# A change to a kernel

A Trainium2 kernel in raw Bass. Each change is traced through the code before it is run; then its result is given, and at the end why.

## The inputs

From the reference program:

~~~python
kernel_name = 'mk_xattn_ffn_d1_seqx_r4_4ec89c'
~~~

The reference program's inputs, by name, type and shape:

~~~text
x: float32 [16, 128, 256]
ctx_1024: float32 [16, 128, 256]
L0_xattn_q_w: float32 [256, 256]
L0_xattn_k_w: float32 [256, 256]
L0_xattn_norm_w: float32 [256]
L0_xattn_gate_w: float32 [256, 256]
L0_xattn_gate_b: float32 [256]
L0_ffn_combine_weights: float32 [2048, 8]
L0_ffn_top_idx: int32 [512, 8]
L0_ffn_W1: float32 [8, 256, 1024]
L0_ffn_b1: float32 [8, 1024]
L0_ffn_W2: float32 [8, 1024, 256]
L0_ffn_b2: float32 [8, 256]
~~~

## The kernel

This version passes the check below.

~~~python
import concourse.bass as bass
from concourse import mybir
from contextlib import ExitStack
def build_xattn_moe(nc, x_in, ctx_in, q_w, k_w, norm_w, gate_w, gate_b, comb_w, top_idx, W1, b1, W2, b2, out):
    F32, F32R, BF16, I32, U32 = (mybir.dt.float32, mybir.dt.float32r, mybir.dt.bfloat16,
                                 mybir.dt.int32, mybir.dt.uint32)
    ALU, ACT = mybir.AluOpType, mybir.ActivationFunctionType
    ds = bass.ds
    P = 128
    NB, S, H = x_in.shape
    N = NB * S
    KH = H // P
    NPAIR = NB // 2
    SCALE = float(H) ** -0.5
    C, NE = top_idx.shape
    FF = W1.shape[2]
    NF = FF // P
    NT = C // P
    ROW = H + NE
    LN_EPS, RMS_EPS = 1e-5, 1e-6
    PIECE = 512
    W1C = KH * FF
    WC = W1C + NF * H
    NCH = 4
    CH = WC // NCH
    DUP = 1024.0
    SKIP = 4096.0
    MASKED = -1e30
    ctx = ExitStack()
    with ctx:
        def sb(name, shape, dt=F32):
            return ctx.enter_context(nc.sbuf_tensor(name, shape, dt))
        def sem(name):
            return ctx.enter_context(nc.semaphore(name))
        rows_dram = nc.dram_tensor("token_rows", [N, ROW], F32, kind="Internal").ap()
        ident = sb("ident", [P, P])
        causal = sb("causal", [P, 2 * S])
        norm_w_bc = sb("norm_w_bc", [P, 2 * H])
        norm_wT = sb("norm_wT", [P, KH])
        gate_b_bc = sb("gate_b_bc", [P, H])
        Mqk = sb("Mqk", [P, KH, H])
        gateT = sb("gateT", [P, KH, H])
        bias_rows = sb("bias_rows", [NE * NF, P])
        biasT = sb("biasT", [P, NE * NF])
        wts = sb("wts", [P, 3, KH, H])
        x_all = sb("x_all", [P, NB * H])
        idx_all = sb("idx_all", [P, NT, NE], I32)
        idx_f = sb("idx_f", [P, NT * NE])
        idx_rows = sb("idx_rows", [P, C * NE], I32)
        x3 = x_all[:, :].rearrange("p (b h) -> p b h", h=H)
        bn6 = sb("bn6", [P, NB, 6])
        mv = sb("mv", [P, NB, 2])
        pow_in = sb("pow_in", [P, 2, NB])
        pow_out = sb("pow_out", [P, 2, NB])
        half_neg = sb("half_neg", [P, 2, NB])
        rms_t = sb("rms_t", [P, NB])
        rms = sb("rms", [P, NB])
        h = sb("h", [P, 2, 2, H])
        hn_cnat = sb("hn_cnat", [P, 2, 2 * 2 * H])
        normed = sb("normed", [P, 2, 2, H])
        hn = hn_cnat[:, 0, :].rearrange("p (s b h) -> p s b h", s=2, b=2)
        cnat = hn_cnat[:, 1, :].rearrange("p (s b h) -> p s b h", s=2, b=2)
        keysT = sb("keysT", [P, 2, KH, 2 * S])
        hnT = sb("hnT", [P, 2, KH, 2 * S])
        qT = sb("qT", [P, KH, 2 * S])
        probs = sb("probs", [P, 2, 2 * S])
        probsT = sb("probsT", [P, 2, 2, S])
        gate_t = sb("gate_t", [P, 2 * H])
        diff = sb("diff", [P, 2, H])
        x_plus_h = sb("x_plus_h", [P, 2, 2 * H])
        x2 = sb("x2", [P, 2, 2, H])
        xn2 = sb("xn2", [P, 2, 2, H])
        mx = sb("mx", [P, 2])
        neg_mx = sb("neg_mx", [P, 2])
        rsum = sb("rsum", [P, 2])
        rinv = sb("rinv", [P, 2])
        bn6b = sb("bn6b", [P, 2, 6])
        mv2 = sb("mv2", [P, 2, 2, 2])
        var_eps = sb("var_eps", [P, 2, 2])
        rstd2 = sb("rstd2", [P, 2, 2])
        shift2 = sb("shift2", [P, 2, 2])
        w_raw = sb("w_raw", [P, WC])
        w_hi = sb("w_hi", [P, 2, WC], F32R)
        w_lo = sb("w_lo", [P, 2, WC], F32R)
        x_hi = sb("x_hi", [P, 2, KH, C], F32R)
        x_lo = sb("x_lo", [P, 2, KH, C], F32R)
        g_hi = sb("g_hi", [P, 2, C], F32R)
        g_lo = sb("g_lo", [P, 2, C], F32R)
        seen = sb("seen", [P, NT, C], BF16)
        junk = sb("junk", [P, C], BF16)
        total = sb("total", [P, NT])
        factor = sb("factor", [P, NT])
        skip_f = sb("skip_f", [P, NT])
        gidx = sb("gidx", [P, 2, NT], I32)
        sidx = sb("sidx", [P, NT], I32)
        xg = x_all[:, 0:2 * NT * ROW].rearrange("p (s t r) -> p s t r", s=2, t=NT)
        accg = x_all[:, 2 * NT * ROW:2 * NT * ROW + NT * H].rearrange("p (t h) -> p t h", h=H)
        b2_bc = hn_cnat[:, :, :].rearrange("p a c -> p (a c)")
        g32 = keysT[:, :, :, :].rearrange("p f k c -> p f (k c)")
        newrow = h[:, :, :, :].rearrange("p s b h -> p (s b) h")
        banks = [ctx.enter_context(nc.psum_tensor(f"bank{i}", [P, 512], F32)) for i in range(8)]
        ps_hnT = banks[0][:, :].rearrange("p (k b t) -> p k b t", k=KH, b=2)
        ps_cT = banks[1][:, :].rearrange("p (k b t) -> p k b t", k=KH, b=2)
        ps_q = banks[2][:, :].rearrange("p (k t) -> p k t", k=KH)
        ps_log = [banks[3][:, 0:2 * S], banks[4][:, 0:2 * S]]
        ps_gate = banks[5][:, :].rearrange("p (b t) -> p b t", b=2)
        ps_pT = banks[6][:, :].rearrange("p (b j s) -> p b j s", b=2, j=2)
        ps_pv = banks[7][:, :].rearrange("p (b t) -> p b t", b=2)
        ps_up = banks[0:2]
        ps_xT = banks[2:4]
        ps_down = [b[:, 0:H] for b in banks[4:8]]
        x_in_s = [sem(f"x_loaded{g}") for g in range(4)]
        c_in_s = [sem(f"ctx_loaded{s}") for s in range(2)]
        wts_in = sem("qk_weights_loaded")
        gatew_in = sem("gate_weight_loaded")
        bc_in = sem("broadcasts_loaded")
        bias_in = sem("bias_loaded")
        b2_in = sem("b2_loaded")
        idx_in = sem("idx_loaded")
        idxrows_in = sem("idx_rows_loaded")
        comb_in = sem("combine_copied")
        w_in = [sem(f"w_chunk_loaded{c}") for c in range(NCH)]
        consts = sem("pool_constants")
        ident_rdy = sem("ident_ready")
        setup_mm = sem("setup_products")
        setup_ev = sem("setup_evacuated")
        idx_rdy = sem("idx_float_ready")
        st_x = sem("x_stats")
        pow_rdy = sem("x_pow_done")
        x_steps = sem("x_stats_steps")
        h_rdy = sem("h_ready")
        hn_rdy = sem("hn_ready")
        n_rdy = sem("normed_ready")
        hnT_mm = sem("hn_transposed")
        cT_mm = sem("context_transposed")
        hnT_ev = sem("hnT_ready")
        nT_ev = sem("normedT_ready")
        cT_ev = sem("contextT_ready")
        q_mm = sem("query_product")
        q_ev = sem("qT_ready")
        log_mm = sem("logits_product")
        log_rdy = sem("masked_logits_max")
        neg_rdy = sem("neg_max_ready")
        exp_rdy = sem("exp_done")
        pT_mm = sem("probs_transposed")
        pT_ev = sem("probsT_ready")
        gate_mm = sem("gate_product")
        gate_rdy = sem("gate_logit_ready")
        tanh_rdy = sem("tanh_done")
        pv_mm = sem("values_product")
        ri_rdy = sem("inverse_sum_ready")
        diff_rdy = sem("diff_ready")
        mix_rdy = sem("mixed_ready")
        xh_rdy = sem("x_plus_h_ready")
        x2_rdy = sem("x2_ready")
        st2 = sem("x2_stats")
        ve_rdy = sem("x2_var_eps_ready")
        rstd_rdy = sem("x2_rstd_ready")
        shift_rdy = sem("x2_shift_ready")
        xn_rdy = sem("xn2_ready")
        x2_out = [sem(f"x2_stored{s}") for s in range(2)]
        xn_out = [sem(f"xn2_stored{s}") for s in range(2)]
        whi_rdy = sem("w_hi_ready")
        wlo_rdy = sem("w_lo_ready")
        gidx_rdy = sem("gather_idx_ready")
        xg_in = [sem(f"rows_gathered{s}") for s in range(2)]
        acc_in = sem("sums_gathered")
        scat = sem("sums_scattered")
        xT_mm = sem("rows_transposed")
        xhi_rdy = sem("x_hi_ready")
        xlo_rdy = sem("x_lo_ready")
        up_mm = sem("up_product")
        g_rdy = sem("gelu_done")
        glo_rdy = sem("g_lo_ready")
        out_mm = sem("expert_output")
        accb_rdy = sem("bias_added_to_sums")
        new_rdy = sem("new_sums_ready")
        tot_rdy = sem("slot_totals")
        skip_rdy = sem("skip_ready")
        fac_rdy = sem("factor_ready")
        sidx_rdy = sem("scatter_idx_ready")
        waits_taken = sem("waits_taken")
        block = ctx.enter_context(nc.Block())
        def take_waits(eng):
            eng.sem_inc(waits_taken, 1)
        def each_item(eng, body):
            body(0, 0, 0)
            with eng.Fori(0, 3) as i:
                body(2 * i + 1, 1, i)
                body(2 * i + 2, 0, i + 1)
            body(7, 1, 3)
        def is_first(item):
            return isinstance(item, int) and item == 0
        def is_last(item):
            return isinstance(item, int) and item == 7
        def w_chunk(e, c):
            if c < KH:
                return W1[ds(e, 1), c * P:(c + 1) * P, :].rearrange("e p f -> p (e f)")
            t = NF // (NCH - KH)
            return W2[ds(e, 1), (c - KH) * t * P:(c - KH + 1) * t * P, :].rearrange("e (f p) d -> p (e f) d", p=P)
        def w_chunk_dst(c):
            dst = w_raw[:, c * CH:(c + 1) * CH]
            return dst if c < KH else dst.rearrange("p (f d) -> p f d", d=H)
        @block.sync
        def _(sp):
            x_v = x_in.rearrange("b s h -> s b h")
            c_v = ctx_in.rearrange("b s h -> s b h")
            def row_broadcast(dst, vec):
                n = vec.shape[0]
                return sp.dma_start(dst, vec.rearrange("(a h) -> a h", a=1).broadcast_to([P, n]))
            def load_x(g, b0, b1_):
                sp.dma_start(x3[:, b0:b1_, :], x_v[:, b0:b1_, :]).then_inc(x_in_s[g], 16)
            def load_ctx(p):
                sp.dma_start(cnat[:, p % 2, :, :], c_v[:, 2 * p:2 * p + 2, :]).then_inc(c_in_s[p % 2], 16)
            def load_weight(n, w, loaded):
                sp.dma_start(wts[:, n, :, :], w.rearrange("(k p) h -> p k h", p=P)).then_inc(loaded, 16)
            load_x(0, 0, 2)
            load_weight(0, q_w, wts_in)
            load_weight(1, k_w, wts_in)
            load_x(1, 2, 4)
            for n in range(2):
                row_broadcast(norm_w_bc[:, n * H:(n + 1) * H], norm_w).then_inc(bc_in, 16)
            sp.dma_start(norm_wT[:, :], norm_w.rearrange("(k p) -> p k", p=P), allow_slow_non_contiguous=True)\
                .then_inc(bc_in, 16)
            load_ctx(0)
            load_weight(2, gate_w, gatew_in)
            row_broadcast(gate_b_bc[:, :], gate_b).then_inc(bc_in, 16)
            load_x(2, 4, 10)
            load_ctx(1)
            load_x(3, 10, NB)
            for c in range(NCH):
                sp.dma_start(w_chunk_dst(c), w_chunk(0, c)).then_inc(w_in[c], 16)
            sp.dma_start(bias_rows[:, :], b1.rearrange("e (f p) -> (e f) p", p=P)).then_inc(bias_in, 16)
            sp.dma_start(idx_all[:, :, :], top_idx.rearrange("(p t) e -> p t e", t=NT)).then_inc(idx_in, 16)
            sp.dma_start(rows_dram[:, H:ROW], comb_w).then_inc(comb_in, 16)
            out_v = out.rearrange("b s h -> s b h")
            rows_v = rows_dram.rearrange("(b s) r -> s b r", s=S)
            for p in range(1, NPAIR + 1):
                if p + 1 < NPAIR:
                    sp.wait_ge(pv_mm, p)
                    load_ctx(p + 1)
                r = p - 1
                sp.wait_ge(x2_rdy, r + 1)
                sp.dma_start(out_v[:, 2 * r:2 * r + 2, :], x2[:, r % 2, :, :]).then_inc(x2_out[r % 2], 16)
                sp.wait_ge(xn_rdy, 2 * r + 2)
                sp.dma_start(rows_v[:, 2 * r:2 * r + 2, 0:H], xn2[:, r % 2, :, :]).then_inc(xn_out[r % 2], 16)
                if p == 1:
                    row_broadcast(idx_rows[:, :], top_idx.rearrange("c e -> (c e)")).then_inc(idxrows_in, 16)
                if r % 2 == 1:
                    sp.wait_ge(wlo_rdy, r + 1)
                    sp.dma_start(w_chunk_dst(r // 2), w_chunk(1, r // 2)).then_inc(w_in[r // 2], 16)
            sp.wait_ge(pv_mm, NPAIR)
            row_broadcast(b2_bc, b2.rearrange("e h -> (e h)")).then_inc(b2_in, 16)
            with sp.Fori(2, NE) as e:
                for c in range(NCH):
                    sp.wait_ge(wlo_rdy, 8 * e - 8 + 2 * c + 2)
                    sp.dma_start(w_chunk_dst(c), w_chunk(e, c)).then_inc(w_in[c], 16)
        @block.gpsimd
        def _(pool):
            g = nc.gpsimd
            g.memset(ident[:, :], 0.0).then_inc(consts, 1)
            g.memset(half_neg[:, :, :], -0.5).then_inc(consts, 1)
            g.memset(causal[:, :], 0.0).then_inc(consts, 1)
            g.memset(seen[:, :, :], 1.0).then_inc(consts, 1)
            pool.wait_ge(consts, 4)
            g.affine_select(out=ident[:, :], in_=ident[:, :], compare_op=ALU.not_equal, fill=1.0, base=0,
                            pattern=[[-1, P]], channel_multiplier=1).then_inc(ident_rdy, 1)
            g.affine_select(out=causal[:, 0:S], in_=causal[:, 0:S], compare_op=ALU.is_ge, fill=MASKED, base=0,
                            pattern=[[-1, S]], channel_multiplier=1).then_inc(ident_rdy, 1)
            def x_powers(b0, b1_, n):
                pool.wait_ge(st_x, n)
                g.tensor_tensor(pow_out[:, :, b0:b1_], pow_in[:, :, b0:b1_], half_neg[:, :, b0:b1_], ALU.pow)\
                    .then_inc(pow_rdy, 1)
            def normed_rows(p, s):
                pool.wait_ge(hn_rdy, 2 * p + 2)
                g.tensor_tensor(normed[:, s, :, :].rearrange("p b h -> p (b h)"),
                                hn[:, s, :, :].rearrange("p b h -> p (b h)"), norm_w_bc[:, :], ALU.mult)\
                    .then_inc(n_rdy, 1)
            x_powers(0, 2, 1)
            x_powers(2, 4, 2)
            pool.wait_ge(bc_in, 64)
            normed_rows(0, 0)
            x_powers(4, NB, 3)
            for t in range(NT):
                g.affine_select(out=seen[:, t, :], in_=seen[:, t, :], compare_op=ALU.is_ge, fill=DUP, base=-t,
                                pattern=[[1, C]], channel_multiplier=-NT).then_inc(consts, 1)
            def rstd(r, s):
                pool.wait_ge(ve_rdy, r + 1)
                g.tensor_tensor(rstd2[:, s, :], var_eps[:, s, :], half_neg[:, 0, 0:2], ALU.pow).then_inc(rstd_rdy, 1)
            def attention(p, s, use):
                pool.wait_ge(h_rdy, 2 * p + 2)
                g.tensor_tensor(x_plus_h[:, s, :], x_all[:, ds(p * (2 * H), 2 * H)],
                                h[:, s, :, :].rearrange("p b h -> p (b h)"), ALU.add).then_inc(xh_rdy, 1)
                if not is_last(p):
                    normed_rows(p + 1, 1 - s)
                if not is_first(p):
                    rstd(p - 1, 1 - s)
            each_item(pool, attention)
            rstd(7, 1)
            idx = bass.IndirectOffsetOnAxis
            flat = out.rearrange("b s h -> (b s) h")
            def gather_rows(s):
                take_waits(pool)
                for t in range(NT):
                    g.indirect_dma_start(xg[:, s, t, :], None, rows_dram, idx(gidx[:, s, t:t + 1].bitcast(U32), 0))\
                        .then_inc(xg_in[s], 16)
            def gather_sums(s):
                take_waits(pool)
                for t in range(NT):
                    g.indirect_dma_start(accg[:, t, :], None, flat, idx(gidx[:, s, t:t + 1].bitcast(U32), 0))\
                        .then_inc(acc_in, 16)
            def scatter_sums(e):
                for t in range(NT):
                    pool.wait_ge(new_rdy, NT * e + t + 1)
                    take_waits(pool)
                    g.indirect_dma_start(flat, idx(sidx[:, t:t + 1].bitcast(U32), 0), newrow[:, t, :], None,
                                         bounds_check=N - 1, oob_is_err=False).then_inc(scat, 16)
            pool.wait_ge(comb_in, 16)
            for s in range(2):
                pool.wait_ge(xn_out[s], 16 * (NPAIR // 2) + 16)
                pool.wait_ge(x2_out[s], 16 * (NPAIR // 2) + 16)
            pool.wait_ge(gidx_rdy, 1)
            gather_rows(0)
            def expert(e, s, use):
                if not is_last(e):
                    pool.wait_ge(gidx_rdy, e + 2)
                    gather_rows(1 - s)
                if not is_first(e):
                    scatter_sums(e - 1)
                    pool.wait_ge(scat, 16 * NT * e)
                gather_sums(s)
            each_item(pool, expert)
            scatter_sums(7)
            pool.wait_ge(scat, 16 * NT * NE)
        @block.scalar
        def _(act):
            a = nc.scalar
            for s in range(2):
                act.sem_inc(x2_out[s], 16)
                act.sem_inc(xn_out[s], 16)
            act.wait_ge(setup_mm, 1)
            a.copy(Mqk[:, 0, :], ps_log[0]).then_inc(setup_ev, 1)
            a.copy(Mqk[:, 1, :], ps_log[1]).then_inc(setup_ev, 1)
            def normed_transposed(p):
                act.wait_ge(hnT_mm, p + 1)
                for k in range(KH):
                    a.activation(keysT[:, :, k, 0:S], ps_hnT[:, k, :, :], ACT.Copy, scale=norm_wT[:, k:k + 1])\
                        .then_inc(nT_ev, 1)
            def hn_transposed(p, s):
                a.copy(hnT[:, s, :, :], ps_hnT.rearrange("p k b t -> p k (b t)")).then_inc(hnT_ev, 1)
            def query(p):
                act.wait_ge(q_mm, p + 1)
                a.copy(qT[:, :, :], ps_q).then_inc(q_ev, 1)
            def context_transposed(p):
                act.wait_ge(cT_mm, p + 1)
                a.copy(keysT[:, :, :, S:2 * S].rearrange("p b k t -> p k b t"), ps_cT).then_inc(cT_ev, 1)
            act.wait_ge(bc_in, 64)
            normed_transposed(0)
            hn_transposed(0, 0)
            query(0)
            context_transposed(0)
            act.wait_ge(setup_mm, 2)
            a.copy(gateT[:, :, :], ps_gate).then_inc(setup_ev, 1)
            for c in range(NCH):
                act.wait_ge(w_in[c], 16)
            def normalised_x2(r, s, use):
                act.wait_ge(xn_out[s], 16 * use + 16)
                act.wait_ge(shift_rdy, r + 1)
                for b in range(2):
                    a.activation(xn2[:, s, b, :], x2[:, s, b, :], ACT.Identity, bias=shift2[:, s, b:b + 1],
                                 scale=rstd2[:, s, b:b + 1]).then_inc(xn_rdy, 1)
            def attention(p, s, use):
                for b in range(2):
                    act.wait_ge(neg_rdy, 2 * p + b + 1)
                    a.activation(probs[:, b, :], probs[:, b, :], ACT.Exp, bias=neg_mx[:, b:b + 1], scale=SCALE,
                                 accum_out=rsum[:, b:b + 1]).then_inc(exp_rdy, 1)
                if not is_last(p):
                    normed_transposed(p + 1)
                    hn_transposed(p + 1, 1 - s)
                act.wait_ge(pT_mm, p + 1)
                a.copy(probsT[:, :, :, :], ps_pT).then_inc(pT_ev, 1)
                if not is_last(p):
                    query(p + 1)
                    context_transposed(p + 1)
                act.wait_ge(gate_rdy, 2 * p + 2)
                a.activation(gate_t[:, :], gate_t[:, :], ACT.Tanh, scale=0.5).then_inc(tanh_rdy, 1)
                col = ds(p * PIECE, PIECE)
                a.copy(w_hi[:, 0, col], w_raw[:, col]).then_inc(whi_rdy, 1)
                if not is_first(p):
                    normalised_x2(p - 1, 1 - s, use if s == 1 else use - 1)
            each_item(act, attention)
            normalised_x2(7, 1, 3)
            act.wait_ge(setup_mm, 3)
            a.copy(biasT[:, :], banks[0][:, 0:NE * NF]).then_inc(setup_ev, 1)
            def x_hi_part(e, s):
                for k in range(KH):
                    act.wait_ge(xT_mm, KH * e + k + 1)
                    a.copy(x_hi[:, s, k, :], ps_xT[k][:, :]).then_inc(xhi_rdy, 1)
            x_hi_part(0, 0)
            def expert(e, s, use):
                for f in range(NF):
                    act.wait_ge(up_mm, NF * e + f + 1)
                    bias = biasT[:, ds(e * NF + f, 1)]
                    a.activation(g32[:, f % 2, :], ps_up[f % 2][:, :], ACT.Gelu_apprx_tanh, bias=bias)
                    a.activation(g_hi[:, f % 2, :], ps_up[f % 2][:, :], ACT.Gelu_apprx_tanh, bias=bias)\
                        .then_inc(g_rdy, 1)
                    if not is_last(e):
                        if f % 2 == 0:
                            act.wait_ge(w_in[f // 2], 16 * e + 32)
                        col = slice(f * PIECE, (f + 1) * PIECE)
                        a.copy(w_hi[:, 1 - s, col], w_raw[:, col]).then_inc(whi_rdy, 1)
                        if f == 4:
                            x_hi_part(e + 1, 1 - s)
            each_item(act, expert)
        @block.vector
        def _(dve):
            v = nc.vector
            steps = [0]
            def x_stats(b0, b1_, group):
                dve.wait_ge(x_in_s[group], 16)
                for b in range(b0, b1_):
                    v.bn_stats(bn6[:, b, :], x3[:, b, :]).then_inc(x_steps, 1)
                steps[0] += b1_ - b0
                dve.wait_ge(x_steps, steps[0])
                for b in range(b0, b1_):
                    v.bn_aggr(mv[:, b, :], bn6[:, b, :]).then_inc(x_steps, 1)
                steps[0] += b1_ - b0
            def x_variances(b0, b1_):
                dve.wait_ge(x_steps, steps[0])
                v.tensor_scalar(pow_in[:, 0, b0:b1_], mv[:, b0:b1_, 1], LN_EPS, None, ALU.add)
                v.tensor_scalar(pow_in[:, 1, b0:b1_], mv[:, b0:b1_, 1], 1.0 + RMS_EPS, LN_EPS * RMS_EPS,
                                ALU.mult, ALU.add).then_inc(st_x, 1)
            def x_rms(b0, b1_, n):
                dve.wait_ge(pow_rdy, n)
                v.tensor_tensor(rms_t[:, b0:b1_], pow_in[:, 1, b0:b1_], pow_out[:, 1, b0:b1_], ALU.mult)\
                    .then_inc(x_steps, 1)
                steps[0] += 1
                dve.wait_ge(x_steps, steps[0])
                v.tensor_tensor(rms[:, b0:b1_], rms_t[:, b0:b1_], pow_out[:, 0, b0:b1_], ALU.mult)\
                    .then_inc(x_steps, 1)
                steps[0] += 1
            mvf = mv[:, :, :].rearrange("p b c -> p (b c)")
            def hn_rows(p, s):
                for b in range(2):
                    v.tensor_scalar(hn[:, s, b, :], x_all[:, ds((2 * p + b) * H, H)], mvf[:, ds(4 * p + 2 * b, 1)],
                                    pow_out[:, 1, ds(2 * p + b, 1)], ALU.subtract, ALU.mult).then_inc(hn_rdy, 1)
            def h_rows(p, s, reused=True):
                if reused:
                    dve.wait_ge(xh_rdy, p - 1)
                    dve.wait_ge(diff_rdy, 2 * p - 2)
                for b in range(2):
                    v.tensor_scalar(h[:, s, b, :], x_all[:, ds((2 * p + b) * H, H)], mvf[:, ds(4 * p + 2 * b, 1)],
                                    pow_out[:, 0, ds(2 * p + b, 1)], ALU.subtract, ALU.mult).then_inc(h_rdy, 1)
            x_stats(0, 2, 0)
            x_variances(0, 2)
            x_stats(2, 4, 1)
            x_variances(2, 4)
            dve.wait_ge(pow_rdy, 1)
            hn_rows(0, 0)
            h_rows(0, 0, False)
            dve.wait_ge(pow_rdy, 2)
            hn_rows(1, 1)
            h_rows(1, 1, False)
            x_rms(0, 4, 2)
            x_stats(4, 10, 2)
            x_stats(10, NB, 3)
            x_variances(4, NB)
            dve.wait_ge(idx_in, 16)
            v.tensor_copy(idx_f[:, :], idx_all[:, :, :].rearrange("p t e -> p (t e)")).then_inc(idx_rdy, 1)
            v.tensor_copy(gidx[:, 0, :], idx_all[:, :, 0]).then_inc(gidx_rdy, 1)
            dve.wait_ge(ident_rdy, 2)
            dve.wait_ge(bc_in, 64)
            def finish_diff(p, s):
                for b in range(2):
                    if b == 0:
                        dve.wait_ge(pv_mm, p + 1)
                        dve.wait_ge(ri_rdy, p + 1)
                    v.scalar_tensor_tensor(diff[:, b, :], ps_pv[:, b, :], rinv[:, b:b + 1], h[:, s, b, :],
                                           ALU.mult, ALU.subtract).then_inc(diff_rdy, 1)
            def mix(p):
                dve.wait_ge(tanh_rdy, p + 1)
                dve.wait_ge(diff_rdy, 2 * p + 2)
                d = diff[:, :, :].rearrange("p b h -> p (b h)")
                v.scalar_tensor_tensor(d, gate_t[:, :], 1.0, d, ALU.add, ALU.mult).then_inc(mix_rdy, 1)
            def residual(p, s, use):
                dve.wait_ge(mix_rdy, p + 1)
                dve.wait_ge(xh_rdy, p + 1)
                dve.wait_ge(x2_out[s], 16 * use + 16)
                v.scalar_tensor_tensor(x2[:, s, :, :].rearrange("p b h -> p (b h)"),
                                       diff[:, :, :].rearrange("p b h -> p (b h)"), 0.5, x_plus_h[:, s, :],
                                       ALU.mult, ALU.add).then_inc(x2_rdy, 1)
            def stats2(p, s):
                dve.wait_ge(x2_rdy, p + 1)
                for b in range(2):
                    v.bn_stats(bn6b[:, b, :], x2[:, s, b, :]).then_inc(st2, 1)
            def aggr2(p, s):
                for b in range(2):
                    dve.wait_ge(st2, 4 * p + b + 1)
                    take_waits(dve)
                    v.bn_aggr(mv2[:, s, b, :], bn6b[:, b, :]).then_inc(st2, 1)
                dve.wait_ge(st2, 4 * p + 4)
                v.tensor_scalar(var_eps[:, s, :], mv2[:, s, :, 1], LN_EPS, None, ALU.add).then_inc(ve_rdy, 1)
            def shift(r, s):
                dve.wait_ge(rstd_rdy, r + 1)
                v.scalar_tensor_tensor(shift2[:, s, :], mv2[:, s, :, 0], -1.0, rstd2[:, s, :], ALU.mult, ALU.mult)\
                    .then_inc(shift_rdy, 1)
            def attention(p, s, use):
                last_use = use if s == 1 else use - 1
                if not is_first(p):
                    finish_diff(p - 1, 1 - s)
                    if not is_last(p):
                        hn_rows(p + 1, 1 - s)
                if not is_first(p):
                    dve.wait_ge(pT_mm, p)
                for b in range(2):
                    dve.wait_ge(log_mm, 2 * p + b + 1)
                    take_waits(dve)
                    v.tensor_tensor_reduce(out=probs[:, b, :], in0=ps_log[b], in1=causal[:, :], scale=1.0,
                                           scalar=-3.0e38, op0=ALU.add, op1=ALU.max, accum_out=mx[:, b:b + 1])\
                        .then_inc(log_rdy, 1)
                for b in range(2):
                    dve.wait_ge(log_rdy, 2 * p + b + 1)
                    v.tensor_scalar(neg_mx[:, b:b + 1], mx[:, b:b + 1], -SCALE, None, ALU.mult).then_inc(neg_rdy, 1)
                if not is_first(p):
                    if not is_last(p):
                        h_rows(p + 1, 1 - s)
                    mix(p - 1)
                    residual(p - 1, 1 - s, last_use)
                dve.wait_ge(gate_mm, p + 1)
                if is_first(p):
                    dve.wait_ge(x_steps, rms_steps)
                else:
                    dve.wait_ge(mix_rdy, p)
                for b in range(2):
                    v.scalar_tensor_tensor(gate_t[:, b * H:(b + 1) * H], ps_gate[:, b, :], rms[:, ds(2 * p + b, 1)],
                                           gate_b_bc[:, :], ALU.mult, ALU.add).then_inc(gate_rdy, 1)
                if is_first(p):
                    x_rms(4, NB, 3)
                else:
                    stats2(p - 1, 1 - s)
                dve.wait_ge(whi_rdy, p + 1)
                col = ds(p * PIECE, PIECE)
                v.tensor_tensor(w_lo[:, 0, col], w_raw[:, col], w_hi[:, 0, col].bitcast(F32), ALU.subtract)\
                    .then_inc(wlo_rdy, 1)
                if not is_first(p):
                    aggr2(p - 1, 1 - s)
                dve.wait_ge(exp_rdy, 2 * p + 2)
                v.reciprocal(rinv[:, :], rsum[:, :]).then_inc(ri_rdy, 1)
                if is_first(p):
                    dve.wait_ge(x_steps, steps[0])
                else:
                    shift(p - 1, 1 - s)
            rms_steps = steps[0]
            each_item(dve, attention)
            finish_diff(7, 1)
            mix(7)
            residual(7, 1, 3)
            stats2(7, 1)
            aggr2(7, 1)
            shift(7, 1)
            def x_lo_part(e, s):
                for k in range(KH):
                    dve.wait_ge(xhi_rdy, KH * e + k + 1)
                    v.tensor_tensor(x_lo[:, s, k, :], ps_xT[k][:, :], x_hi[:, s, k, :].bitcast(F32), ALU.subtract)\
                        .then_inc(xlo_rdy, 1)
            def add_bias(e):
                dve.wait_ge(acc_in, 16 * NT * (e + 1))
                dve.wait_ge(fac_rdy, e + 1)
                for t in range(NT):
                    v.scalar_tensor_tensor(accg[:, t, :], b2_bc[:, ds(e * H, H)], factor[:, t:t + 1], accg[:, t, :],
                                           ALU.mult, ALU.add).then_inc(accb_rdy, 1)
            def new_sums(e):
                dve.wait_ge(accb_rdy, NT * e + NT)
                for t in range(NT):
                    dve.wait_ge(out_mm, NT * e + t + 1)
                    v.scalar_tensor_tensor(newrow[:, t, :], ps_down[t], factor[:, t:t + 1],
                                           accg[:, t, :], ALU.mult, ALU.add).then_inc(new_rdy, 1)
            TOTALS_AT = (2, 3, 4, 5)
            rows_by_expert = idx_rows[:, :].rearrange("p (c e) -> p e c", e=NE)
            def slot_total(e, t):
                v.scalar_tensor_tensor(junk[:, :], rows_by_expert[:, ds(e, 1), :].rearrange("p a c -> p (a c)"),
                                       idx_f[:, ds(t * NE + e, 1)], seen[:, t, :], ALU.is_equal, ALU.mult,
                                       accum_out=total[:, t:t + 1]).then_inc(tot_rdy, 1)
            x_lo_part(0, 0)
            dve.wait_ge(idxrows_in, 16)
            dve.wait_ge(idx_rdy, 1)
            dve.wait_ge(consts, 4 + NT)
            dve.wait_ge(b2_in, 16)
            def expert(e, s, use):
                if not is_last(e):
                    if not is_first(e):
                        dve.wait_ge(acc_in, 16 * NT * e)
                    v.tensor_copy(gidx[:, 1 - s, :], idx_all[:, :, ds(e + 1, 1)].rearrange("p t a -> p (t a)"))\
                        .then_inc(gidx_rdy, 1)
                for f in range(NF):
                    dve.wait_ge(g_rdy, NF * e + f + 1)
                    v.tensor_tensor(g_lo[:, f % 2, :], g32[:, f % 2, :], g_hi[:, f % 2, :].bitcast(F32), ALU.subtract)\
                        .then_inc(glo_rdy, 1)
                    if f == 0 and not is_first(e):
                        new_sums(e - 1)
                    if not is_last(e):
                        col = slice(f * PIECE, (f + 1) * PIECE)
                        dve.wait_ge(whi_rdy, 8 * e + 8 + f + 1)
                        v.tensor_tensor(w_lo[:, 1 - s, col], w_raw[:, col], w_hi[:, 1 - s, col].bitcast(F32),
                                        ALU.subtract).then_inc(wlo_rdy, 1)
                        if f == 5:
                            x_lo_part(e + 1, 1 - s)
                    if f in TOTALS_AT:
                        n = TOTALS_AT.index(f)
                        if not is_first(e):
                            dve.wait_ge(tot_rdy, NT * e + n)
                        elif n:
                            dve.wait_ge(tot_rdy, n)
                        slot_total(e, n)
                    if f == 6:
                        dve.wait_ge(tot_rdy, NT * e + NT)
                        v.tensor_tensor(factor[:, :], total[:, :],
                                        xg[:, s, :, ds(e + H, 1)].rearrange("p t a -> p (t a)"), ALU.mult)\
                            .then_inc(fac_rdy, 1)
                        v.tensor_scalar(skip_f[:, :], total[:, :], DUP, SKIP, ALU.is_ge, ALU.mult).then_inc(skip_rdy, 1)
                        dve.wait_ge(skip_rdy, e + 1)
                        if not is_first(e):
                            dve.wait_ge(scat, 16 * NT * e)
                        v.tensor_tensor(sidx[:, :], skip_f[:, :],
                                        idx_f[:, :].rearrange("p (t e) -> p t e", e=NE)[:, :, ds(e, 1)]
                                        .rearrange("p t a -> p (t a)"), ALU.add).then_inc(sidx_rdy, 1)
                    if f == NF - 1:
                        add_bias(e)
            each_item(dve, expert)
            dve.wait_ge(sidx_rdy, NE)
            new_sums(7)
        @block.tensor
        def _(pe):
            t_ = nc.tensor
            pe.wait_ge(wts_in, 32)
            pe.wait_ge(ident_rdy, 2)
            for m in range(KH):
                for k in range(KH):
                    last = t_.matmul(ps_log[m], wts[:, 0, k, m * P:(m + 1) * P], wts[:, 1, k, :],
                                     start=(k == 0), stop=(k == KH - 1))
            last.then_inc(setup_mm, 1)
            def hn_transposes(p, s):
                pe.wait_ge(hn_rdy, 2 * p + 2)
                if not is_first(p):
                    pe.wait_ge(hnT_ev, p)
                for k in range(KH):
                    for b in range(2):
                        last = t_.transpose(ps_hnT[:, k, b, :], hn[:, s, b, k * P:(k + 1) * P], ident[:, :])
                last.then_inc(hnT_mm, 1)
            def context_transposes(p, s, use):
                pe.wait_ge(c_in_s[s], 16 * use + 16)
                for k in range(KH):
                    for b in range(2):
                        last = t_.transpose(ps_cT[:, k, b, :], cnat[:, s, b, k * P:(k + 1) * P], ident[:, :])
                last.then_inc(cT_mm, 1)
            def query(p):
                pe.wait_ge(nT_ev, 2 * p + 2)
                for m in range(KH):
                    for k in range(KH):
                        last = t_.matmul(ps_q[:, m, :].rearrange("p (b t) -> p b t", b=2), Mqk[:, k, m * P:(m + 1) * P],
                                         keysT[:, :, k, 0:S], start=(k == 0), stop=(k == KH - 1))
                last.then_inc(q_mm, 1)
            hn_transposes(0, 0)
            pe.wait_ge(setup_ev, 2)
            query(0)
            context_transposes(0, 0, 0)
            pe.wait_ge(gatew_in, 16)
            for k in range(KH):
                for o in range(KH):
                    last = t_.transpose(ps_gate[:, k, o * P:(o + 1) * P], wts[:, 2, o, k * P:(k + 1) * P], ident[:, :])
            last.then_inc(setup_mm, 1)
            def attention(p, s, use):
                pe.wait_ge(q_ev, p + 1)
                pe.wait_ge(cT_ev, p + 1)
                for b in range(2):
                    if not is_first(p):
                        pe.wait_ge(log_rdy, 2 * p - 1 + b)
                    for k in range(KH):
                        last = t_.matmul(ps_log[b], qT[:, k, b * S:(b + 1) * S], keysT[:, b, k, :],
                                         start=(k == 0), stop=(k == KH - 1))
                    last.then_inc(log_mm, 1)
                if not is_last(p):
                    hn_transposes(p + 1, 1 - s)
                pe.wait_ge(hnT_ev, p + 1)
                if is_first(p):
                    pe.wait_ge(setup_ev, 3)
                else:
                    pe.wait_ge(gate_rdy, 2 * p)
                for b in range(2):
                    for k in range(KH):
                        last = t_.matmul(ps_gate[:, b, :], hnT[:, s, k, b * S:(b + 1) * S], gateT[:, k, :],
                                         start=(k == 0), stop=(k == KH - 1))
                last.then_inc(gate_mm, 1)
                pe.wait_ge(exp_rdy, 2 * p + 2)
                for b in range(2):
                    for j in range(2):
                        last = t_.transpose(ps_pT[:, b, j, :], probs[:, b, j * S:(j + 1) * S], ident[:, :])
                last.then_inc(pT_mm, 1)
                if not is_last(p):
                    query(p + 1)
                    context_transposes(p + 1, 1 - s, use if s == 0 else use + 1)
                pe.wait_ge(pT_ev, p + 1)
                pe.wait_ge(n_rdy, p + 1)
                if not is_first(p):
                    pe.wait_ge(diff_rdy, 2 * p)
                for b in range(2):
                    for j in range(2):
                        values = normed if j == 0 else cnat
                        last = t_.matmul(ps_pv[:, b, :], probsT[:, b, j, :], values[:, s, b, :],
                                         start=(j == 0), stop=(j == 1))
                last.then_inc(pv_mm, 1)
            each_item(pe, attention)
            pe.wait_ge(bias_in, 16)
            t_.transpose(banks[0][:, 0:NE * NF], bias_rows[:, :], ident[0:NE * NF, 0:NE * NF]).then_inc(setup_mm, 1)
            def three_passes(dst, lhs_hi, lhs_lo, rhs_hi, rhs_lo, first, last_one):
                t_.matmul(dst, lhs_hi, rhs_hi, start=first, stop=False)
                t_.matmul(dst, lhs_hi, rhs_lo, start=False, stop=False)
                return t_.matmul(dst, lhs_lo, rhs_hi, start=False, stop=last_one)
            def rows_transposed(e, s, use):
                pe.wait_ge(xg_in[s], 16 * NT * (use + 1))
                if not is_first(e):
                    pe.wait_ge(xlo_rdy, KH * e)
                for k in range(KH):
                    for t in range(NT):
                        last = t_.transpose(ps_xT[k][:, t * P:(t + 1) * P], xg[:, s, t, k * P:(k + 1) * P], ident[:, :])
                    last.then_inc(xT_mm, 1)
            def up(e, s, f):
                if f == 0:
                    pe.wait_ge(xlo_rdy, KH * e + KH)
                    pe.wait_ge(wlo_rdy, 8 * e + 4)
                if not (is_first(e) and f < 2):
                    pe.wait_ge(g_rdy, NF * e + f - 1)
                for k in range(KH):
                    c = slice(k * FF + f * P, k * FF + (f + 1) * P)
                    last = three_passes(ps_up[f % 2][:, :], w_hi[:, s, c], w_lo[:, s, c], x_hi[:, s, k, :],
                                        x_lo[:, s, k, :], k == 0, k == KH - 1)
                last.then_inc(up_mm, 1)
            def down(e, s, f):
                if f == 0:
                    pe.wait_ge(wlo_rdy, 8 * e + 8)
                pe.wait_ge(glo_rdy, NF * e + f + 1)
                for t in range(NT):
                    if f == 0 and not is_first(e):
                        pe.wait_ge(new_rdy, NT * e - NT + t + 1)
                    g = slice(t * P, (t + 1) * P)
                    c = slice(W1C + f * H, W1C + (f + 1) * H)
                    last = three_passes(ps_down[t], g_hi[:, f % 2, g], g_lo[:, f % 2, g], w_hi[:, s, c],
                                        w_lo[:, s, c], f == 0, f == NF - 1)
                    if f == NF - 1:
                        last.then_inc(out_mm, 1)
            rows_transposed(0, 0, 0)
            def expert(e, s, use):
                up(e, s, 0)
                if not is_first(e):
                    down(e - 1, 1 - s, NF - 1)
                up(e, s, 1)
                down(e, s, 0)
                for f in range(2, NF):
                    if f == 4 and not is_last(e):
                        rows_transposed(e + 1, 1 - s, use if s == 0 else use + 1)
                    up(e, s, f)
                    down(e, s, f - 1)
            each_item(pe, expert)
            down(7, 1, NF - 1)
_INS = ['x', 'ctx_1024', 'L0_xattn_q_w', 'L0_xattn_k_w', 'L0_xattn_norm_w', 'L0_xattn_gate_w', 'L0_xattn_gate_b',
        'L0_ffn_combine_weights', 'L0_ffn_top_idx', 'L0_ffn_W1', 'L0_ffn_b1', 'L0_ffn_W2', 'L0_ffn_b2']
def kernel(**inputs):
    import numpy as _np
    import concourse.bacc as _bacc
    from concourse import mybir as _mybir
    from concourse.bass_utils import run_bass_kernel_spmd as _run
    nc = _bacc.Bacc("TRN2", target_bir_lowering=False, num_devices=1)
    arrays, args = {}, []
    for name in _INS:
        a = _np.ascontiguousarray(inputs[name])
        arrays[f"in_{name}_dram"] = a
        args.append(nc.dram_tensor(f"in_{name}_dram", a.shape, _mybir.dt.from_np(a.dtype), kind="ExternalInput").ap())
    args.append(nc.dram_tensor("out_0_dram", inputs["x"].shape, _mybir.dt.float32, kind="ExternalOutput").ap())
    build_xattn_moe(nc, *args)
    r = _run(nc, [arrays], core_ids=[0])
    return r.results[0]["out_0_dram"]
~~~

## The check

Each version is built for the chip and then run in the instruction-level simulator with its race detector on. The run must end, and the outputs must be finite and agree with the reference within bounds. A version can fail by a data race, a semaphore race, a deadlock, NaN or inf, wrong values, a read of memory that it has not written, or a refusal by the build. The simulator fills memory that was never written with NaN and refuses most reads of bytes that still belong to an earlier tile.

## Change 1, to the kernel above

~~~diff
--- before.py
+++ after.py
@@ -21,6 +21,7 @@
     PIECE = 512
     W1C = KH * FF
     WC = W1C + NF * H
+    IDX_PARTS = 4
     NCH = 4
     CH = WC // NCH
     DUP = 1024.0
@@ -244,8 +245,12 @@
                 sp.dma_start(out_v[:, 2 * r:2 * r + 2, :], x2[:, r % 2, :, :]).then_inc(x2_out[r % 2], 16)
                 sp.wait_ge(xn_rdy, 2 * r + 2)
                 sp.dma_start(rows_v[:, 2 * r:2 * r + 2, 0:H], xn2[:, r % 2, :, :]).then_inc(xn_out[r % 2], 16)
-                if p == 1:
-                    row_broadcast(idx_rows[:, :], top_idx.rearrange("c e -> (c e)")).then_inc(idxrows_in, 16)
+                if p <= IDX_PARTS:
+                    n = C * NE // IDX_PARTS
+                    row_broadcast(idx_rows[:, r * n:(r + 1) * n], top_idx.rearrange("c e -> (c e)")[r * n:(r + 1) * n])\
+                        .then_inc(idxrows_in, 16)
+                if r == NPAIR - 1:
+                    sp.wait_ge(xg_in[0], 16 * NT)
                 if r % 2 == 1:
                     sp.wait_ge(wlo_rdy, r + 1)
                     sp.dma_start(w_chunk_dst(r // 2), w_chunk(1, r // 2)).then_inc(w_in[r // 2], 16)
@@ -280,10 +285,6 @@
             x_powers(2, 4, 2)
             pool.wait_ge(bc_in, 64)
             normed_rows(0, 0)
-            x_powers(4, NB, 3)
-            for t in range(NT):
-                g.affine_select(out=seen[:, t, :], in_=seen[:, t, :], compare_op=ALU.is_ge, fill=DUP, base=-t,
-                                pattern=[[1, C]], channel_multiplier=-NT).then_inc(consts, 1)
             def rstd(r, s):
                 pool.wait_ge(ve_rdy, r + 1)
                 g.tensor_tensor(rstd2[:, s, :], var_eps[:, s, :], half_neg[:, 0, 0:2], ALU.pow).then_inc(rstd_rdy, 1)
@@ -292,8 +293,17 @@
                 g.tensor_tensor(x_plus_h[:, s, :], x_all[:, ds(p * (2 * H), 2 * H)],
                                 h[:, s, :, :].rearrange("p b h -> p (b h)"), ALU.add).then_inc(xh_rdy, 1)
                 if not is_last(p):
+                    if not is_first(p):
+                        pool.wait_ge(pv_mm, p)
+                        take_waits(pool)
                     normed_rows(p + 1, 1 - s)
-                if not is_first(p):
+                if is_first(p):
+                    x_powers(4, 10, 3)
+                    x_powers(10, NB, 4)
+                    for t in range(NT):
+                        g.affine_select(out=seen[:, t, :], in_=seen[:, t, :], compare_op=ALU.is_ge, fill=DUP, base=-t,
+                                        pattern=[[1, C]], channel_multiplier=-NT).then_inc(consts, 1)
+                else:
                     rstd(p - 1, 1 - s)
             each_item(pool, attention)
             rstd(7, 1)
@@ -338,9 +348,6 @@
             for s in range(2):
                 act.sem_inc(x2_out[s], 16)
                 act.sem_inc(xn_out[s], 16)
-            act.wait_ge(setup_mm, 1)
-            a.copy(Mqk[:, 0, :], ps_log[0]).then_inc(setup_ev, 1)
-            a.copy(Mqk[:, 1, :], ps_log[1]).then_inc(setup_ev, 1)
             def normed_transposed(p):
                 act.wait_ge(hnT_mm, p + 1)
                 for k in range(KH):
@@ -354,15 +361,17 @@
             def context_transposed(p):
                 act.wait_ge(cT_mm, p + 1)
                 a.copy(keysT[:, :, :, S:2 * S].rearrange("p b k t -> p k b t"), ps_cT).then_inc(cT_ev, 1)
+            act.wait_ge(setup_mm, 1)
+            a.copy(Mqk[:, 0, :], ps_log[0]).then_inc(setup_ev, 1)
             act.wait_ge(bc_in, 64)
             normed_transposed(0)
+            act.wait_ge(setup_mm, 2)
+            a.copy(Mqk[:, 1, :], ps_log[1]).then_inc(setup_ev, 1)
             hn_transposed(0, 0)
             query(0)
             context_transposed(0)
-            act.wait_ge(setup_mm, 2)
+            act.wait_ge(setup_mm, 3)
             a.copy(gateT[:, :, :], ps_gate).then_inc(setup_ev, 1)
-            for c in range(NCH):
-                act.wait_ge(w_in[c], 16)
             def normalised_x2(r, s, use):
                 act.wait_ge(xn_out[s], 16 * use + 16)
                 act.wait_ge(shift_rdy, r + 1)
@@ -379,18 +388,21 @@
                     hn_transposed(p + 1, 1 - s)
                 act.wait_ge(pT_mm, p + 1)
                 a.copy(probsT[:, :, :, :], ps_pT).then_inc(pT_ev, 1)
+                if is_first(p):
+                    for c in range(NCH):
+                        act.wait_ge(w_in[c], 16)
+                col = ds(p * PIECE, PIECE)
+                a.copy(w_hi[:, 0, col], w_raw[:, col]).then_inc(whi_rdy, 1)
+                act.wait_ge(gate_rdy, 2 * p + 2)
+                a.activation(gate_t[:, :], gate_t[:, :], ACT.Tanh, scale=0.5).then_inc(tanh_rdy, 1)
                 if not is_last(p):
                     query(p + 1)
                     context_transposed(p + 1)
-                act.wait_ge(gate_rdy, 2 * p + 2)
-                a.activation(gate_t[:, :], gate_t[:, :], ACT.Tanh, scale=0.5).then_inc(tanh_rdy, 1)
-                col = ds(p * PIECE, PIECE)
-                a.copy(w_hi[:, 0, col], w_raw[:, col]).then_inc(whi_rdy, 1)
                 if not is_first(p):
                     normalised_x2(p - 1, 1 - s, use if s == 1 else use - 1)
             each_item(act, attention)
             normalised_x2(7, 1, 3)
-            act.wait_ge(setup_mm, 3)
+            act.wait_ge(setup_mm, 4)
             a.copy(biasT[:, :], banks[0][:, 0:NE * NF]).then_inc(setup_ev, 1)
             def x_hi_part(e, s):
                 for k in range(KH):
@@ -453,21 +465,17 @@
                                     pow_out[:, 0, ds(2 * p + b, 1)], ALU.subtract, ALU.mult).then_inc(h_rdy, 1)
             x_stats(0, 2, 0)
             x_variances(0, 2)
+            dve.wait_ge(pow_rdy, 1)
+            hn_rows(0, 0)
             x_stats(2, 4, 1)
             x_variances(2, 4)
-            dve.wait_ge(pow_rdy, 1)
-            hn_rows(0, 0)
             h_rows(0, 0, False)
             dve.wait_ge(pow_rdy, 2)
             hn_rows(1, 1)
             h_rows(1, 1, False)
             x_rms(0, 4, 2)
             x_stats(4, 10, 2)
-            x_stats(10, NB, 3)
-            x_variances(4, NB)
-            dve.wait_ge(idx_in, 16)
-            v.tensor_copy(idx_f[:, :], idx_all[:, :, :].rearrange("p t e -> p (t e)")).then_inc(idx_rdy, 1)
-            v.tensor_copy(gidx[:, 0, :], idx_all[:, :, 0]).then_inc(gidx_rdy, 1)
+            x_variances(4, 10)
             dve.wait_ge(ident_rdy, 2)
             dve.wait_ge(bc_in, 64)
             def finish_diff(p, s):
@@ -507,10 +515,10 @@
             def attention(p, s, use):
                 last_use = use if s == 1 else use - 1
                 if not is_first(p):
+                    if not is_last(p):
+                        dve.wait_ge(n_rdy, p)
+                        hn_rows(p + 1, 1 - s)
                     finish_diff(p - 1, 1 - s)
-                    if not is_last(p):
-                        hn_rows(p + 1, 1 - s)
-                if not is_first(p):
                     dve.wait_ge(pT_mm, p)
                 for b in range(2):
                     dve.wait_ge(log_mm, 2 * p + b + 1)
@@ -522,36 +530,40 @@
                     dve.wait_ge(log_rdy, 2 * p + b + 1)
                     v.tensor_scalar(neg_mx[:, b:b + 1], mx[:, b:b + 1], -SCALE, None, ALU.mult).then_inc(neg_rdy, 1)
                 if not is_first(p):
-                    if not is_last(p):
-                        h_rows(p + 1, 1 - s)
                     mix(p - 1)
                     residual(p - 1, 1 - s, last_use)
+                    stats2(p - 1, 1 - s)
+                else:
+                    x_stats(10, NB, 3)
                 dve.wait_ge(gate_mm, p + 1)
                 if is_first(p):
-                    dve.wait_ge(x_steps, rms_steps)
+                    dve.wait_ge(x_steps, steps[0])
                 else:
                     dve.wait_ge(mix_rdy, p)
                 for b in range(2):
                     v.scalar_tensor_tensor(gate_t[:, b * H:(b + 1) * H], ps_gate[:, b, :], rms[:, ds(2 * p + b, 1)],
                                            gate_b_bc[:, :], ALU.mult, ALU.add).then_inc(gate_rdy, 1)
                 if is_first(p):
-                    x_rms(4, NB, 3)
+                    x_variances(10, NB)
                 else:
-                    stats2(p - 1, 1 - s)
+                    aggr2(p - 1, 1 - s)
+                    if not is_last(p):
+                        h_rows(p + 1, 1 - s)
+                dve.wait_ge(exp_rdy, 2 * p + 2)
+                v.reciprocal(rinv[:, :], rsum[:, :]).then_inc(ri_rdy, 1)
                 dve.wait_ge(whi_rdy, p + 1)
                 col = ds(p * PIECE, PIECE)
                 v.tensor_tensor(w_lo[:, 0, col], w_raw[:, col], w_hi[:, 0, col].bitcast(F32), ALU.subtract)\
                     .then_inc(wlo_rdy, 1)
-                if not is_first(p):
-                    aggr2(p - 1, 1 - s)
-                dve.wait_ge(exp_rdy, 2 * p + 2)
-                v.reciprocal(rinv[:, :], rsum[:, :]).then_inc(ri_rdy, 1)
                 if is_first(p):
+                    x_rms(4, NB, 4)
                     dve.wait_ge(x_steps, steps[0])
                 else:
                     shift(p - 1, 1 - s)
-            rms_steps = steps[0]
             each_item(dve, attention)
+            dve.wait_ge(idx_in, 16)
+            v.tensor_copy(idx_f[:, :], idx_all[:, :, :].rearrange("p t e -> p (t e)")).then_inc(idx_rdy, 1)
+            v.tensor_copy(gidx[:, 0, :], idx_all[:, :, 0]).then_inc(gidx_rdy, 1)
             finish_diff(7, 1)
             mix(7)
             residual(7, 1, 3)
@@ -582,7 +594,7 @@
                                        idx_f[:, ds(t * NE + e, 1)], seen[:, t, :], ALU.is_equal, ALU.mult,
                                        accum_out=total[:, t:t + 1]).then_inc(tot_rdy, 1)
             x_lo_part(0, 0)
-            dve.wait_ge(idxrows_in, 16)
+            dve.wait_ge(idxrows_in, 16 * IDX_PARTS)
             dve.wait_ge(idx_rdy, 1)
             dve.wait_ge(consts, 4 + NT)
             dve.wait_ge(b2_in, 16)
@@ -634,11 +646,11 @@
             t_ = nc.tensor
             pe.wait_ge(wts_in, 32)
             pe.wait_ge(ident_rdy, 2)
-            for m in range(KH):
+            def M_rows(m):
                 for k in range(KH):
                     last = t_.matmul(ps_log[m], wts[:, 0, k, m * P:(m + 1) * P], wts[:, 1, k, :],
                                      start=(k == 0), stop=(k == KH - 1))
-            last.then_inc(setup_mm, 1)
+                last.then_inc(setup_mm, 1)
             def hn_transposes(p, s):
                 pe.wait_ge(hn_rdy, 2 * p + 2)
                 if not is_first(p):
@@ -660,7 +672,9 @@
                         last = t_.matmul(ps_q[:, m, :].rearrange("p (b t) -> p b t", b=2), Mqk[:, k, m * P:(m + 1) * P],
                                          keysT[:, :, k, 0:S], start=(k == 0), stop=(k == KH - 1))
                 last.then_inc(q_mm, 1)
+            M_rows(0)
             hn_transposes(0, 0)
+            M_rows(1)
             pe.wait_ge(setup_ev, 2)
             query(0)
             context_transposes(0, 0, 0)
~~~

### Trace

**Step 1. Hunks in order.**
- `IDX_PARTS = 4`.
- SP: the `idx_rows` broadcast becomes four slices; a wait on `xg_in[0]` is added at `r == NPAIR - 1`.
- Pool: `x_powers(4, ...)` and the `seen` selects move into `attention(0)`, the powers split in two; `normed_rows(p + 1)` gains a `pv_mm` wait and `take_waits`.
- ACT setup: the two `Mqk` copies split around `normed_transposed(0)`; `setup_mm` waits become 1, 2, 3, 4; the `w_in` waits move into `attention(0)`; `w_hi` and tanh go before `query(p + 1)`.
- DVE: setup reordered; `x_stats(10, NB, 3)` and later variances move into `attention(0)`; `hn_rows` goes ahead of `finish_diff` with an `n_rdy` wait; `h_rows`, `stats2`, `aggr2` and the reciprocal move; index copies move after the loop; the `idxrows_in` target changes.
- PE: `M_rows(0)`, `hn_transposes(0, 0)`, `M_rows(1)`, each M row incrementing `setup_mm`.

**Step 2. Setup counts.** PE increments `setup_mm` at M row 0 (1), M row 1 (2), gate transposes (3), bias transpose (4). ACT copies bank 3 after 1, bank 4 after 2, bank 5 after 3, bank 0 after 4. `setup_ev` goes 1, 2 for `Mqk`, 3 for `gateT`; PE waits 2 before `query(0)` and 3 before the first gate product. M row 1 writes bank 4 while ACT may read bank 3: different banks. Could ACT and PE stick? ACT holds at `hnT_mm >= 1`; PE reaches it after `hn_rdy >= 2`, needing DVE and `pow_rdy >= 1`. No cycle.

**Step 3. Statistics.** `st_x`: (0,2) 1, (2,4) 2, (4,10) 3, (10,16) 4. Pool powers wait for 1, 2, 3, 4 and raise `pow_rdy` likewise. `x_rms(0, 4, 2)` and `x_rms(4, NB, 4)` match. In `attention(0)` `dve.wait_ge(x_steps, steps[0])` follows `x_stats(10, NB, 3)` and covers the first `rms` and every aggregate; `x_variances(10, NB)` waits again. `rms_steps` has no reader left. `hn_rows(2, 0)` in `attention(1)` reads `pow_out` columns 4 and 5, after `pow_rdy >= 4`. Can pool's wait for `st_x >= 4` hang? DVE raises it after `gate_mm >= 1`; PE gets there with `hn_rdy` 4, `hnT_ev` 1 and `setup_ev` 3, none from pool beyond what it did earlier. `h_rdy` 2 and `hn_rdy` 4, which pool needs first, come from DVE setup.

**Step 4. `hn` overwritten early.** In `attention(p)`, `hn_rows(p + 1, 1 - s)` overwrites the rows of p-1. The old order had `pv_mm >= p` first. Now only:
`dve.wait_ge(n_rdy, p)`
Pool's multiply for p-1 is increment p, so that reader is closed. Is the PE transpose of p-1 still ordered? DVE waited `gate_mm >= p` in `attention(p - 1)`; PE's gate product for p-1 waits `hnT_ev >= p`, which ACT raises after `hnT_mm >= p`. For p=1: `n_rdy` 1 and `gate_mm` 1; p=4: 4 and 4; p=6: 6 and 6. Ordered.

**Step 5. `normed`.** `normed_rows(p + 1, 1 - s)` writes the slot read by the value product of p-1, which raises `pv_mm` to p. Did `hn_rdy` alone still protect this? No longer, since `hn_rows` precedes the `pv_mm` wait. The added `pool.wait_ge(pv_mm, p)` closes it; slot 1 at p=0 is unused. Liveness: `pv_mm` p needs `n_rdy` p, from pool's `attention(p - 2)` (or setup), and `diff_rdy` 2p-2, from DVE's `attention(p - 1)`. Neither needs pool's `attention(p)`. At p=1 the product needs `n_rdy` 1, raised in setup. No cycle.

**Step 6. `h` and `x_plus_h`.** `h_rows(p + 1)` waits `xh_rdy >= p` and `diff_rdy >= 2p`, both readers of p-1. It now follows `residual(p - 1)`, so pool's later write of `x_plus_h` in that slot is after its reader; pool's `rstd(p - 1)` gives the same order. `finish_diff(p - 1)` reads `h` written in DVE's `attention(p - 2)`. Is that read behind a wait? Between them `mix(p - 2)` waits `diff_rdy >= 2p-2`, incremented by a Vector instruction later than those writes in that engine's strict FIFO; `h_rdy` through pool's `xh_rdy` confirms it one trip later. For p=1 and 2, the many `x_steps` waits lie between.

**Step 7. Second statistics.** `stats2(p - 1)` waits `x2_rdy >= p`; `aggr2` waits `st2` 4(p-1)+1, +2 and +4, unchanged. `aggr2` no longer stands behind `whi_rdy >= p + 1`. Can `rstd2` be overwritten while ACT's `normalised_x2(p - 3)` reads it? Pool waits `ve_rdy >= p`; DVE had taken `tanh_rdy >= p` in `mix(p - 1)`, an ACT instruction in `attention(p - 1)`, after that reading in ACT's `attention(p - 2)`. The same fact covers `x2` and `shift2`. `rinv` is rewritten after `mix(p - 1)` has waited `diff_rdy >= 2p`, raised by `finish_diff(p - 1)`; `rsum` is rewritten only after `neg_rdy` of the next trip.

**Step 8. ACT order and cycles.** ACT now waits `gate_rdy >= 2p + 2` before `query(p + 1)`. DVE raises it after `gate_mm` p+1, `mix(p - 1)` (`tanh_rdy` p) and `residual(p - 1)` (`xh_rdy` p, `x2_out`). PE reaches the gate product before `q_ev` p+2 is asked for. `x2_out` for `use` comes from SP's store two rows back; at p=1 and p=2 the preset 16 meets it. `whi_rdy` p+1 follows `pT_mm` p+1, which needs `exp_rdy` only. DVE takes `exp_rdy` then `whi_rdy`. At p=0 the four `w_in` waits precede the first read of `w_raw`, and DVE's reading follows `whi_rdy`. The chunk reload waits `wlo_rdy`, so the 16 level is not overtaken.

**Step 9. SP and indices.** C·NE is 4096 with four chunks of 1024; r = 0..3 covers 0 to 4096, and 4×16 = 64 matches `16 * IDX_PARTS`. At r=7 SP waits `xg_in[0] >= 64` after issuing both last stores. Pool's gather needs those stores, `comb_in` and `gidx_rdy` 1; the latter is copied right after DVE's loop, needing `idx_in`, issued long before. `xn_rdy` 16 follows `shift(7)`. Nothing needs SP's later chunk or `b2`. Could a later gather meet that wait instead? The next gather on slot 0 needs `gidx_rdy` 3, from DVE past `b2_in`, which SP issues afterwards. Ordered. `idx_f` is read after `idx_rdy`, and `gidx[:, 0]` before its first rewrite.

**Step 10. Remaining.** `seen` selects follow pool's `consts >= 4`; DVE waits `consts >= 4 + NT`. Elementwise pool powers keep each core on its own partitions. No new operand kinds or buffers appear. DVE's `n_rdy` wait sits alone before its instruction; pool's two waits are separated by `take_waits`.

**Step 11. Weighing.** No fault was found. The riskiest new access is the early `hn_rows` write, closed by `n_rdy >= p` together with the earlier `gate_mm` wait, with `pv_mm` on pool protecting `normed`. The forecast is a pass, with some doubt about an ordering carried only transitively.

Verdict before the run: it passes the check (chance of passing: 86 in 100).

### Result

The version passed the check.

## Why change 1 passed

A near version failed with a data race:

~~~text
RaceCondition: Single-core race (core 0)
WRITE(normed) without proper synchronization with prior op READ(normed) which is PE instruction #45, but this WRITE is only synchronized with PE instructions through #36.
Prior Instruction I-1895 :  PE Matmult wait:S[normed_ready]>=1 out=[dt.float32@bank7_set:[[512, 128], [1, 256]]] in=[dt.float32@normed_set:[[1024, 128], [1, 256]], dt.float32@probsT_set:[[512, 128], [1, 128]]] start_tensor_calc=True stop_tensor_calc=False tile_size=(128, 128) tile_position=(0, 0) 
[cut]
~~~

From that version to this one:

~~~diff
--- before.py
+++ after.py
@@ -294,4 +294,7 @@
                                 h[:, s, :, :].rearrange("p b h -> p (b h)"), ALU.add).then_inc(xh_rdy, 1)
                 if not is_last(p):
+                    if not is_first(p):
+                        pool.wait_ge(pv_mm, p)
+                        take_waits(pool)
                     normed_rows(p + 1, 1 - s)
                 if is_first(p):
~~~

The place most easily broken is `normed`. `normed_rows(p + 1, 1 - s)` on Pool writes the slot that PE's value product of p-1 reads.

In the passing kernel before the change, DVE ran `hn_rows(p + 1, 1 - s)` after `finish_diff(p - 1, 1 - s)`, whose `dve.wait_ge(pv_mm, p + 1)` becomes `pv_mm >= p`. Pool's wait on `hn_rdy` therefore implied that the value product was done. The change puts `hn_rows` first, behind `dve.wait_ge(n_rdy, p)` only, so `hn_rdy` no longer carries that order. The added `pool.wait_ge(pv_mm, p)` restores it directly.

The near version lacks exactly that wait and its `take_waits`, and the message names the pair: a write of `normed` against PE instruction #45, ordered only through #36. With 256 columns and so KH = 2, counting PE's matmuls and transposes gives #36 as the last `ps_pT` transpose and #45 as the first value product of p = 0, which fits its `S[normed_ready]>=1`. The write is likely `normed_rows(2, 0)`. Its chain stops at #36 because DVE took `whi_rdy` 1, which ACT raises after `pT_mm` 1.

The deciding rule comes from code and message: Pool may rewrite a slot only behind a wait that covers PE's read of it.

The trace in hindsight. The forecast was right. Step 5 decided it: it asked whether `hn_rdy` alone still protected `normed`, answered "No longer", and closed the risk with `pool.wait_ge(pv_mm, p)`; the near version's message bears this out. No step's conclusion is false here. One clause of step 8 is too narrow: `pT_mm` p+1 does not need `exp_rdy` only, since PE's queue first passes the `hn_rdy` and `hnT_ev` waits, and `gate_rdy` 2p (at p=0 `setup_ev` 3), ahead of those transposes. None of these depends on `whi_rdy` p+1, so the absence of a cycle stands. Step 11 ranked the early `hn_rows` write as riskiest, but it named `pv_mm` on Pool as the protection of `normed` too. The pass settles, for the simulator, the doubt about orders carried transitively: the `hn` rewrite behind `n_rdy` and `gate_mm`, and `rstd2` behind `tanh_rdy`. It also settles the liveness of SP's wait on `xg_in[0]`. Nothing was run on a chip.

To carry over. When a producer's write is moved ahead of a wait, list the buffers on other engines that were ordered through that producer's semaphore, and check that each later overwrite is still ordered after the last reader.
